# A change to a kernel

A Trainium2 kernel in Tile for eight cores. Each change is traced through the code before it is run; then its result is given, and at the end why.

## The inputs

From the reference program:

~~~python
kernel_name = 'mk_macaron_d1_jaxref_r8_a7ddfe'
_drawn_inputs = setup_float32
def setup_float32(seed: int=0):
    np.random.seed(seed)
    _w = jnp.asarray
    def _L0_attn_setup():
        import jax, jax.numpy as jnp
        import numpy as np
        H = 32
        DN = 128
        DR = 64
        DV = 128
        DQ = DN + DR
        HID = 512
        NEG_INF = -1e+30
        key = jax.random.key(0)
        k0, k1, k2, k3 = jax.random.split(key, 4)
        B, S = (4, 128)
        hidden_states = jax.random.normal(k0, (B, S, HID), dtype=jnp.float32)
        wq = jax.random.normal(k1, (HID, H * DQ), dtype=jnp.float32) * 0.02
        wkv = jax.random.normal(k2, (HID, H * (DN + DV) + DR), dtype=jnp.float32) * 0.02
        wo = jax.random.normal(k3, (H * DV, HID), dtype=jnp.float32) * 0.02
        return {'hidden_states': hidden_states, 'wq': wq, 'wkv': wkv, 'wo': wo}
    _L0_attn_in = _L0_attn_setup()
    def _L0_ffn_setup():
        import jax, jax.numpy as jnp
        import numpy as np
        BATCH, SEQ, D = (2, 256, 512)
        K, TOPK, RANK = (64, 16, 16)
        ALPHA = 32.0
        SCALING = ALPHA / RANK
        key = jax.random.key(0)
        k1, k2, k3, k4 = jax.random.split(key, 4)
        x = jax.random.normal(k1, (BATCH, SEQ, D), dtype=jnp.float32)
        A = jax.random.normal(k2, (K, RANK, D), dtype=jnp.float32) * 0.02
        B = jax.random.normal(k3, (K, D, RANK), dtype=jnp.float32) * 0.02
        Wr = jax.random.normal(k4, (K, D), dtype=jnp.float32) * 0.02
        return {'x': x, 'A': A, 'B': B, 'Wr': Wr}
    _L0_ffn_in = _L0_ffn_setup()
    _d = {'L0_attn_hidden_states': _L0_attn_in['hidden_states'], 'L0_attn_wq': _L0_attn_in['wq'], 'L0_attn_wkv': _L0_attn_in['wkv'], 'L0_attn_wo': _L0_attn_in['wo'], 'L0_ffn_A': _L0_ffn_in['A'], 'L0_ffn_B': _L0_ffn_in['B'], 'L0_ffn_Wr': _L0_ffn_in['Wr']}
    _x0 = _d['L0_attn_hidden_states']
    _d['L0_attn_hidden_states'] = jax.random.normal(jax.random.fold_in(jax.random.key(0), 1), (4, 256, 512), dtype=_x0.dtype)
    del _x0
    return _d
def setup_float32(seed=0):
    import zlib
    import numpy as np
    out = dict(_drawn_inputs(seed))
    spreads = {}
    factors = {'L0_attn_wq': 4.189, 'L0_ffn_A': 2.73, 'L0_ffn_Wr': 2.896}
    for name, (base, spread) in spreads.items():
        noise = np.random.default_rng([zlib.crc32(name.encode()), seed]).standard_normal(out[name].shape)
        drawn = base * np.exp(spread * noise) if base else spread * noise
        out[name] = jnp.asarray(drawn.astype(out[name].dtype))
    for name, factor in factors.items():
        out[name] = (out[name] * factor).astype(out[name].dtype)
    return out
def setup_inputs():
    return {k: jnp.asarray(v).astype(jnp.bfloat16) for k, v in setup_float32(0).items()}
~~~

## The kernel

This version passes the check below.

~~~python
from concourse import mybir, bass
from concourse.libnrt import PhysicalAddress, get_dma_mask_from_physical, logical_to_physical_core_id
BF = mybir.dt.bfloat16
F32 = mybir.dt.float32
AF = mybir.ActivationFunctionType
ALU = mybir.AluOpType
ENG = mybir.EngineType
NEG = -3.0e38
BIG = 1.0e30
H = 16
def input_shard_spec():
    return {
        "L0_attn_hidden_states": (("core_a", "core_b"), "hbm", None),
        "L0_attn_wq": (None, "hbm"),
        "L0_attn_wo": ("hbm", None),
    }
def _phys(arm, rank):
    return logical_to_physical_core_id(arm.logical - arm.logical % 8 + rank, arm.node_id_4, trn_type="TRN2")
def _peer(arm, rank):
    ph = _phys(arm, rank)
    return PhysicalAddress.from_phys(ph, node_id=arm.node_id_4), get_dma_mask_from_physical(arm.pa.phys, ph)
def _engines_to(arm, src, dst):
    return bin(get_dma_mask_from_physical(_phys(arm, src), _phys(arm, dst))).count("1")
def kernel(tc, ins, outs):
    nc = tc.nc
    out = outs[0]
    x_d = ins["L0_attn_hidden_states"]
    wq_d = ins["L0_attn_wq"]
    wkv_d = ins["L0_attn_wkv"]
    wo_d = ins["L0_attn_wo"]
    a_d = ins["L0_ffn_A"]
    b_d = ins["L0_ffn_B"]
    wr_d = ins["L0_ffn_Wr"]
    with tc.sbuf_pool(name="const", bufs=1) as cp, tc.sbuf_pool(name="work", bufs=3) as wp, tc.psum_pool(name="ps", bufs=1) as pa:
        x_sb = cp.tile([128, 512], BF, name="x_sb")
        x1 = cp.tile([128, 512], F32, name="x1")
        x2 = cp.tile([128, 512], F32, name="x2")
        a_sb = cp.tile([128, 8, 512], BF, name="a_sb")
        at = cp.tile([128, 8, 4, 128], BF, name="at")
        b_raw = cp.tile([128, 256, 16], BF, name="b_raw")
        b2 = cp.tile([128, 8, 512], BF, name="b2")
        wr_sb = cp.tile([64, 512], BF, name="wr_sb")
        wrT = cp.tile([128, 4, 64], BF, name="wrT")
        wq = cp.tile([128, 4, H, 192], BF, name="wq")
        wk = cp.tile([128, 4, H * 128], BF, name="wk")
        wv = cp.tile([128, 4, H * 128], BF, name="wv")
        wo = cp.tile([128, H, 512], BF, name="wo")
        ident = cp.tile([128, 128], BF, name="ident")
        mask = cp.tile([128, 384], F32, name="mask")
        epst = cp.tile([128, 1], F32, name="epst")
        xnT = cp.tile([128, 2, 4, 128], BF, name="xnT")
        attnT = cp.tile([128, H, 256], BF, name="attnT")
        part = cp.tile([128, 512], BF, name="part")
        recv = cp.tile([128, 512], BF, name="recv")
        gath = cp.tile([128, 2, 8, 256], BF, name="gath")
        nc.sync.dma_start(out=x_sb[:], in_=x_d.rearrange("o t d -> (o t) d"))
        nc.scalar.dma_start(out=wr_sb[:], in_=wr_d[:, :])
        a_v = a_d.rearrange("k (rh rr) d -> rh k rr d", rh=2)
        for rh in range(2):
            nc.sync.dma_start(out=a_sb[64 * rh:64 * rh + 64], in_=a_v[rh])
        b_v = b_d.rearrange("k (dh d) r -> dh k (d r)", dh=2)
        for dh in range(2):
            nc.sync.dma_start(out=b_raw[64 * dh:64 * dh + 64].rearrange("p d r -> p (d r)"), in_=b_v[dh])
        par_sp = nc.sync.snap(nc.sync.partition_id() % 2)
        par_act = nc.scalar.snap(nc.scalar.partition_id() % 2)
        par_dve = nc.vector.snap(nc.vector.partition_id() % 2)
        wq_v = wq_d.rearrange("(c p) (h e) -> p c h e", p=128, e=192)
        wkv_v = wkv_d.rearrange("(c p) e -> p c e", p=128)
        wo_v = wo_d.rearrange("(h p) e -> p h e", p=128)
        for g in range(4):
            hs = slice(4 * g, 4 * g + 4)
            nc.sync.dma_start(out=wq[:, :, hs, :], in_=wq_v[:, :, hs, :])
            nc.sync.dma_start(out=wk[:, :, 512 * g:512 * g + 512], in_=wkv_v[:, :, bass.ds(par_sp * 2048 + 512 * g, 512)])
            nc.sync.dma_start(out=wv[:, :, 512 * g:512 * g + 512], in_=wkv_v[:, :, bass.ds(par_sp * 2048 + (4096 + 512 * g), 512)])
            nc.sync.dma_start(out=wo[:, hs, :], in_=wo_v[:, hs, :])
        nc.gpsimd.memset(ident[:], 0.0)
        nc.gpsimd.affine_select(out=ident[:], in_=ident[:], compare_op=ALU.not_equal, fill=1.0, base=0,
                                pattern=[[-1, 128]], channel_multiplier=1)
        nc.vector.memset(epst[:], 1e-5)
        nc.scalar.preload_act_table_set("natural_log_exp_and_others")
        nc.gpsimd.memset(gath[:], 0.0)
        nc.gpsimd.memset(mask[:], 0.0)
        for o in (0, 256):
            nc.gpsimd.affine_select(out=mask[:, o:o + 128], in_=mask[:, o:o + 128], compare_op=ALU.is_ge, fill=BIG,
                                    base=0, pattern=[[-1, 128]], channel_multiplier=1)
        def layernorm(dst, src):
            st = wp.tile([128, 6], F32, name="ln_st")
            mv = wp.tile([128, 2], F32, name="ln_mv")
            rs = wp.tile([128, 1], F32, name="ln_rs")
            nc.vector.bn_stats(st[:], src)
            nc.vector.bn_aggr(mv[:], st[:])
            nc.scalar.activation(rs[:], mv[:, 1:2], AF.Ln, bias=epst[:])
            nc.scalar.activation(rs[:], rs[:], AF.Exp, scale=-0.5)
            nc.vector.tensor_scalar(dst, src, mv[:, 0:1], rs[:], op0=ALU.subtract, op1=ALU.mult)
        def transpose_tok(dst, src, copy):
            ps = pa.tile([128, 4, 128], BF, name="ps_x", tag="tr")
            for c in range(4):
                nc.tensor.transpose(ps[:, c, :], src[:, 128 * c:128 * c + 128], ident[:])
            copy(dst, ps[:])
        def route(x_in):
            xn = wp.tile([128, 512], BF, name="xn")
            xt = wp.tile([128, 4, 128], BF, name="xt")
            layernorm(xn[:], x_in)
            transpose_tok(xt[:], xn, nc.vector.tensor_copy)
            pss = pa.tile([128, 64], F32, name="ps_sc", tag="sc", bufs=2)
            for c in range(4):
                nc.tensor.matmul(pss[:], xt[:, c, :], wrT[:, c, :], start=c == 0, stop=c == 3)
            m1 = wp.tile([128, 8], F32, name="m1")
            m2 = wp.tile([128, 8], F32, name="m2")
            s1 = wp.tile([128, 64], F32, name="s1")
            s2 = wp.tile([128, 64], F32, name="s2")
            nm = wp.tile([128, 1], F32, name="nm")
            e = wp.tile([128, 64], F32, name="e")
            g = wp.tile([128, 2, 64], BF, name="g")
            sm = wp.tile([128, 1], F32, name="sm")
            rs = wp.tile([128, 1], F32, name="rs")
            nc.vector.max(m1[:], pss[:])
            nc.vector.tensor_scalar(nm[:], m1[:, 0:1], -1.0, None, op0=ALU.mult)
            nc.vector.match_replace(s1[:], m1[:], pss[:], NEG)
            nc.scalar.activation(e[:], pss[:], AF.Exp, bias=nm[:])
            nc.vector.max(m2[:], s1[:])
            nc.vector.match_replace(s2[:], m2[:], s1[:], NEG)
            nc.vector.scalar_tensor_tensor(g[:, 0, :], s2[:], NEG, e[:], op0=ALU.is_le, op1=ALU.mult, accum_out=sm[:])
            nc.vector.tensor_copy(g[:, 1, :], g[:, 0, :])
            nc.vector.reciprocal(rs[:], sm[:])
            return xt, g, rs
        def gates_T(g):
            psg = pa.tile([128, 128], BF, name="ps_g", tag="acc")
            nc.tensor.transpose(psg[:], g[:].rearrange("p a b -> p (a b)"), ident[:])
            gt = wp.tile([128, 128], BF, name="gt")
            nc.scalar.copy(gt[:], psg[:])
            return gt
        def hidden(xt, gt):
            hg = wp.tile([128, 8, 128], BF, name="hg")
            for q in range(2):
                psh = pa.tile([128, 4, 128], F32, name="ps_h", tag="mm", bufs=2)
                for r in range(4):
                    for c in range(4):
                        nc.tensor.matmul(psh[:, r, :], at[:, 4 * q + r, c, :], xt[:, c, :], start=c == 0, stop=c == 3)
                nc.vector.tensor_tensor(hg[:, 4 * q:4 * q + 4, :], psh[:], gt[:, None, :].broadcast_to([128, 4, 128]), op=ALU.mult)
            return hg
        with tc.collective(replica_groups=[list(range(8))], shared_outs=[xnT[:], recv[:], gath[:]], sems=4) as cc:
            ps = pa.tile([128, 4, 64], BF, name="ps_wr", tag="tr")
            for c in range(4):
                nc.tensor.transpose(ps[:, c, :], wr_sb[:, 128 * c:128 * c + 128], ident[0:64, 0:64])
            nc.vector.tensor_copy(wrT[:], ps[:])
            xt, g, rs = route(x_sb[:])
            for r in range(0, 8, 2):
                ps = pa.tile([128, 2, 4, 128], BF, name="ps_a", tag=("tr", "acc")[r // 2 % 2])
                for rr in range(2):
                    for c in range(4):
                        nc.tensor.transpose(ps[:, rr, c, :], a_sb[:, r + rr, 128 * c:128 * c + 128], ident[:])
                (nc.vector.tensor_copy if r % 4 else nc.scalar.copy)(at[:, r:r + 2], ps[:])
            gt = gates_T(g)
            hg = hidden(xt, gt)
            for r in range(0, 8, 2):
                for dh in range(2):
                    psb = pa.tile([128, 2, 256], F32, name="ps_b", tag=("mm", "sc")[dh], bufs=2)
                    dp = slice(64 * dh, 64 * dh + 64)
                    for rr in range(2):
                        for rh in range(2):
                            nc.tensor.matmul(psb[64 * rh:64 * rh + 64, rr, :], ident[dp, dp], b_raw[dp, :, 8 * rh + r + rr],
                                             start=True, stop=True)
                    (nc.vector.tensor_copy if dh else nc.scalar.copy)(b2[:, r:r + 2, 256 * dh:256 * dh + 256], psb[:])
            pso = pa.tile([128, 512], F32, name="ps_o", tag="mm", bufs=2)
            for r in range(8):
                nc.tensor.matmul(pso[:], hg[:, r, :], b2[:, r, :], start=r == 0, stop=r == 7)
            nc.vector.scalar_tensor_tensor(x1[:], pso[:], rs[:], x_sb[:], op0=ALU.mult, op1=ALU.add)
            xn = wp.tile([128, 512], BF, name="xn")
            layernorm(xn[:], x1[:])
            transpose_tok(xnT[:, bass.ds(par_act, 1), :, :], xn, nc.scalar.copy)
            for arm in tc.SwitchCoreId([ENG.Pool], n=512):
                r = arm.logical % 8
                pe, msk = _peer(arm, r ^ 1)
                cc.remote_dma(xnT[:, r & 1], xnT[:, r & 1], remote_sem=cc.sems[0], pid=pe.pnc,
                              routing_id=pe.rid, dma_engine_mask=msk)
            cc.wait_inc(cc.sems[0], 16, acquire=[xnT[:]])
            pswo = pa.tile([128, 2, 512], F32, name="pswo")
            qT, kT, vT, psV, pn_of, pT_of = {}, {}, {}, {}, {}, {}
            def proj_q(p):
                qT[p] = wp.tile([128, 2, 256], BF, name="qT")
                ps = pa.tile([128, 2, 256], F32, name="ps_q", tag="mm", bufs=2)
                for hh in range(2):
                    for c in range(4):
                        nc.tensor.matmul(ps[:, hh, :], wq[:, c, 2 * p + hh, 0:128], xnT[:, :, c, :], start=c == 0, stop=c == 3)
                nc.scalar.activation(qT[p][:], ps[:], AF.Copy, scale=-(192.0 ** -0.5))
            def proj_k(p):
                kT[p] = wp.tile([128, 2, 256], BF, name="kT")
                ps = pa.tile([128, 2, 256], F32, name="ps_k", tag="mm", bufs=2)
                for hh in range(2):
                    h = 2 * p + hh
                    for c in range(4):
                        nc.tensor.matmul(ps[:, hh, :], wk[:, c, 128 * h:128 * h + 128], xnT[:, :, c, :], start=c == 0, stop=c == 3)
                nc.scalar.copy(kT[p][:], ps[:])
            def proj_v(q, t, part_):
                if part_ == 0:
                    vT[q, t] = wp.tile([128, 512], BF, name=f"v{t}", bufs=2)
                    psV[t] = pa.tile([128, 512], F32, name="ps_v", tag="mm", bufs=2)
                for c in (0, 1) if part_ == 0 else (2, 3):
                    nc.tensor.matmul(psV[t][:], xnT[:, t, c, :], wv[:, c, 512 * q:512 * q + 512], start=c == 0, stop=c == 3)
                if part_:
                    nc.scalar.copy(vT[q, t][:], psV[t][:])
            QS = (slice(0, 128), slice(128, 384))
            def scores(h):
                p, hh = divmod(h, 2)
                pss = pa.tile([128, 384], F32, name="ps_s", tag="sc", bufs=2)
                nc.tensor.matmul(pss[:, 0:128], qT[p][:, hh, 0:128], kT[p][:, hh, 0:128], start=True, stop=True)
                nc.tensor.matmul(pss[:, 128:384], qT[p][:, hh, 128:256], kT[p][:, hh, :], start=True, stop=True)
                mn = wp.tile([128, 2], F32, name="mn")
                su = wp.tile([128, 2], F32, name="su")
                ri = wp.tile([128, 2], F32, name="ri")
                pr = wp.tile([128, 384], BF, name="pr")
                pn = pn_of[h] = wp.tile([128, 384], BF, name="pn")
                for qi, sl in enumerate(QS):
                    nc.vector.tensor_tensor_reduce(pss[:, sl], pss[:, sl], mask[:, sl], 1.0, 3.0e38,
                                                   op0=ALU.add, op1=ALU.min, accum_out=mn[:, qi:qi + 1])
                for qi, sl in enumerate(QS):
                    nc.scalar.activation(pr[:, sl], pss[:, sl], AF.Exp, bias=mn[:, qi:qi + 1], scale=-1.0,
                                         accum_out=su[:, qi:qi + 1])
                nc.vector.reciprocal(ri[:], su[:])
                for qi, sl in enumerate(QS):
                    nc.vector.tensor_scalar(pn[:, sl], pr[:, sl], ri[:, qi:qi + 1], None, op0=ALU.mult)
            def transp(h):
                pst = pa.tile([128, 384], BF, name="ps_t", tag="tr")
                for b in range(3):
                    nc.tensor.transpose(pst[:, 128 * b:128 * b + 128], pn_of[h][:, 128 * b:128 * b + 128], ident[:])
                pT_of[h] = wp.tile([128, 384], BF, name="pT")
                nc.vector.tensor_copy(pT_of[h][:], pst[:])
            def pv(h):
                q, hv = h // 4, (h % 4) * 128
                psa = pa.tile([128, 256], F32, name="ps_at", tag="acc")
                nc.tensor.matmul(psa[:], vT[q, 0][:, hv:hv + 128], pT_of[h][:, 0:256], start=True, stop=False)
                nc.tensor.matmul(psa[:, 128:256], vT[q, 1][:, hv:hv + 128], pT_of[h][:, 256:384], start=False, stop=True)
                nc.vector.tensor_copy(attnT[:, h, :], psa[:])
            def wo_mm(h):
                for t in range(2):
                    nc.tensor.matmul(pswo[:, t, :], attnT[:, h, 128 * t:128 * t + 128], wo[:, h, :], start=h == 0, stop=h == H - 1)
            with tc.manual_schedule(engines={ENG.PE}):
                proj_q(0)
                proj_k(0)
                scores(0)
                proj_v(0, 0, 0)
                proj_v(0, 0, 1)
                scores(1)
                proj_v(0, 1, 0)
                proj_v(0, 1, 1)
                proj_q(1)
                proj_k(1)
                for i in range(H):
                    if i + 2 < H:
                        scores(i + 2)
                    transp(i)
                    p = i // 2 + 2
                    if p < H // 2:
                        (proj_k if i % 2 else proj_q)(p)
                    pv(i)
                    if i // 4 < 3:
                        proj_v(i // 4 + 1, i % 4 // 2, i % 2)
                    if i:
                        wo_mm(i - 1)
                wo_mm(H - 1)
            own = wp.tile([128, 512], F32, name="own")
            nc.scalar.copy(part[:], pswo[:, bass.ds(1 - par_act, 1), :])
            nc.vector.tensor_tensor(own[:], x1[:], pswo[:, bass.ds(par_dve, 1), :], op=ALU.add)
            for arm in tc.SwitchCoreId([ENG.Pool], n=512):
                pe, msk = _peer(arm, arm.logical % 8 ^ 1)
                cc.remote_dma(recv[:], part[:], remote_sem=cc.sems[1], pid=pe.pnc, routing_id=pe.rid, dma_engine_mask=msk)
            cc.wait_inc(cc.sems[1], 16, acquire=[recv[:]])
            nc.vector.tensor_tensor(x2[:], own[:], recv[:], op=ALU.add)
            xt, g, rs = route(x2[:])
            gt = gates_T(g)
            hg = hidden(xt, gt)
            out_v = out.rearrange("b (t p) d -> p (b t) d", p=128)
            for hf in range(2):
                cs = slice(256 * hf, 256 * hf + 256)
                pso = pa.tile([128, 256], F32, name="ps_o", tag="mm", bufs=2)
                for r in range(8):
                    nc.tensor.matmul(pso[:], hg[:, r, :], b2[:, r, cs], start=r == 0, stop=r == 7)
                nc.vector.scalar_tensor_tensor(gath[:, hf, 0, :], pso[:], rs[:], x2[:, cs], op0=ALU.mult, op1=ALU.add)
            for hf in range(2):
                for arm in tc.SwitchCoreId([ENG.Pool], n=512):
                    r = arm.logical % 8
                    if r:
                        pe, msk = _peer(arm, 0)
                        cc.remote_dma(gath[:, hf, r, :], gath[:, hf, 0, :], remote_sem=cc.sems[2 + hf], pid=pe.pnc,
                                      routing_id=pe.rid, dma_engine_mask=msk)
                    else:
                        cc.wait_inc(cc.sems[2 + hf], sum(_engines_to(arm, q, 0) for q in range(1, 8)), acquire=[gath[:, hf]])
            for hf in range(2):
                nc.sync.dma_start(out=out_v[:, :, 256 * hf:256 * hf + 256], in_=gath[:, hf])
~~~

## The check

Each version is built for the chip and then run in the instruction-level simulator with its race detector on. The run must end, and the outputs must be finite and agree with the reference within bounds. A version can fail by a data race, a semaphore race, a deadlock, NaN or inf, wrong values, a read of memory that it has not written, or a refusal by the build. The simulator fills memory that was never written with NaN and refuses most reads of bytes that still belong to an earlier tile. Tile gives a tile its slot at its first write; tiles of one tag take their slots in the order in which the code first writes them, while other ready work may be reordered; a deadlock over slots is found when the kernel is built.

## Change 1, to the kernel above

~~~diff
--- before.py
+++ after.py
@@ -10,9 +10,11 @@
 H = 16
 def input_shard_spec():
     return {
-        "L0_attn_hidden_states": (("core_a", "core_b"), "hbm", None),
+        "L0_attn_hidden_states": (("core_a", "core_b"), None, None),
         "L0_attn_wq": (None, "hbm"),
         "L0_attn_wo": ("hbm", None),
+        "L0_ffn_A": (None, "hbm", None),
+        "L0_ffn_B": (None, None, "hbm"),
     }
 def _phys(arm, rank):
     return logical_to_physical_core_id(arm.logical - arm.logical % 8 + rank, arm.node_id_4, trn_type="TRN2")
@@ -31,14 +33,14 @@
     a_d = ins["L0_ffn_A"]
     b_d = ins["L0_ffn_B"]
     wr_d = ins["L0_ffn_Wr"]
+    NB = 512 * 8 - 4
     with tc.sbuf_pool(name="const", bufs=1) as cp, tc.sbuf_pool(name="work", bufs=3) as wp, tc.psum_pool(name="ps", bufs=1) as pa:
-        x_sb = cp.tile([128, 512], BF, name="x_sb")
-        x1 = cp.tile([128, 512], F32, name="x1")
-        x2 = cp.tile([128, 512], F32, name="x2")
-        a_sb = cp.tile([128, 8, 512], BF, name="a_sb")
-        at = cp.tile([128, 8, 4, 128], BF, name="at")
-        b_raw = cp.tile([128, 256, 16], BF, name="b_raw")
-        b2 = cp.tile([128, 8, 512], BF, name="b2")
+        x_sb = cp.tile([128, 2, 512], BF, name="x_sb")
+        x1h = cp.tile([128, 2, 512], BF, name="x1h")
+        wz = cp.tile([128, 512], BF, name="wz")
+        a_sb = cp.tile([128, 4, 512], BF, name="a_sb")
+        at = [cp.tile([128, 4, 4, 128], BF, name=f"at{i}") for i in range(2)]
+        bt = [cp.tile([128, 512 * 8], BF, name=f"bt{i}") for i in range(2)]
         wr_sb = cp.tile([64, 512], BF, name="wr_sb")
         wrT = cp.tile([128, 4, 64], BF, name="wrT")
         wq = cp.tile([128, 4, H, 192], BF, name="wq")
@@ -48,134 +50,178 @@
         ident = cp.tile([128, 128], BF, name="ident")
         mask = cp.tile([128, 384], F32, name="mask")
         epst = cp.tile([128, 1], F32, name="epst")
+        scr = cp.tile([1, 1], BF, name="scr")
         xnT = cp.tile([128, 2, 4, 128], BF, name="xnT")
-        attnT = cp.tile([128, H, 256], BF, name="attnT")
+        attnT = [cp.tile([128, 256], BF, name=f"attnT{h}") for h in range(H)]
+        part1 = [cp.tile([128, 512], BF, name=f"part1_{i}") for i in range(2)]
+        recv1 = [cp.tile([128, 512], BF, name=f"recv1_{i}") for i in range(2)]
         part = cp.tile([128, 512], BF, name="part")
         recv = cp.tile([128, 512], BF, name="recv")
         gath = cp.tile([128, 2, 8, 256], BF, name="gath")
-        nc.sync.dma_start(out=x_sb[:], in_=x_d.rearrange("o t d -> (o t) d"))
+        nc.gpsimd.memset(ident[:], 0.0)
+        nc.gpsimd.affine_select(out=ident[:], in_=ident[:], compare_op=ALU.not_equal, fill=1.0, base=0,
+                                pattern=[[-1, 128]], channel_multiplier=1)
+        nc.gpsimd.memset(mask[:], 0.0)
+        for o in (0, 256):
+            nc.gpsimd.affine_select(out=mask[:, o:o + 128], in_=mask[:, o:o + 128], compare_op=ALU.is_ge, fill=BIG,
+                                    base=0, pattern=[[-1, 128]], channel_multiplier=1)
+        nc.vector.memset(wz[:], 0.0)
+        nc.vector.memset(epst[:], 1e-5)
+        x_v = x_d.rearrange("o (t p) d -> p (o t) d", p=128)
+        nc.sync.dma_start(out=x_sb[:, 0], in_=x_v[:, 0])
+        nc.scalar.preload_act_table_set("natural_log_exp_and_others")
+        nc.sync.dma_start(out=x_sb[:, 1], in_=x_v[:, 1])
         nc.scalar.dma_start(out=wr_sb[:], in_=wr_d[:, :])
         a_v = a_d.rearrange("k (rh rr) d -> rh k rr d", rh=2)
         for rh in range(2):
             nc.sync.dma_start(out=a_sb[64 * rh:64 * rh + 64], in_=a_v[rh])
-        b_v = b_d.rearrange("k (dh d) r -> dh k (d r)", dh=2)
-        for dh in range(2):
-            nc.sync.dma_start(out=b_raw[64 * dh:64 * dh + 64].rearrange("p d r -> p (d r)"), in_=b_v[dh])
+        b_v = b_d.rearrange("k d r -> k (d r)")
+        for rh in range(2):
+            nc.sync.dma_start(out=bt[0][64 * rh:64 * rh + 64, 0:NB], in_=b_v[:, 4 * rh:4 * rh + NB])
         par_sp = nc.sync.snap(nc.sync.partition_id() % 2)
-        par_act = nc.scalar.snap(nc.scalar.partition_id() % 2)
+        par_pe = nc.tensor.snap(nc.tensor.partition_id() % 2)
         par_dve = nc.vector.snap(nc.vector.partition_id() % 2)
         wq_v = wq_d.rearrange("(c p) (h e) -> p c h e", p=128, e=192)
         wkv_v = wkv_d.rearrange("(c p) e -> p c e", p=128)
         wo_v = wo_d.rearrange("(h p) e -> p h e", p=128)
-        for g in range(4):
+        def load(g, what):
             hs = slice(4 * g, 4 * g + 4)
-            nc.sync.dma_start(out=wq[:, :, hs, :], in_=wq_v[:, :, hs, :])
-            nc.sync.dma_start(out=wk[:, :, 512 * g:512 * g + 512], in_=wkv_v[:, :, bass.ds(par_sp * 2048 + 512 * g, 512)])
-            nc.sync.dma_start(out=wv[:, :, 512 * g:512 * g + 512], in_=wkv_v[:, :, bass.ds(par_sp * 2048 + (4096 + 512 * g), 512)])
-            nc.sync.dma_start(out=wo[:, hs, :], in_=wo_v[:, hs, :])
-        nc.gpsimd.memset(ident[:], 0.0)
-        nc.gpsimd.affine_select(out=ident[:], in_=ident[:], compare_op=ALU.not_equal, fill=1.0, base=0,
-                                pattern=[[-1, 128]], channel_multiplier=1)
-        nc.vector.memset(epst[:], 1e-5)
-        nc.scalar.preload_act_table_set("natural_log_exp_and_others")
-        nc.gpsimd.memset(gath[:], 0.0)
-        nc.gpsimd.memset(mask[:], 0.0)
-        for o in (0, 256):
-            nc.gpsimd.affine_select(out=mask[:, o:o + 128], in_=mask[:, o:o + 128], compare_op=ALU.is_ge, fill=BIG,
-                                    base=0, pattern=[[-1, 128]], channel_multiplier=1)
+            cs = slice(512 * g, 512 * g + 512)
+            if what == "v":
+                nc.sync.dma_start(out=wv[:, :, cs], in_=wkv_v[:, :, bass.ds(par_sp * 2048 + (4096 + 512 * g), 512)])
+            elif what == "q":
+                nc.sync.dma_start(out=wq[:, :, hs, :], in_=wq_v[:, :, hs, :])
+            elif what == "k":
+                nc.sync.dma_start(out=wk[:, :, cs], in_=wkv_v[:, :, bass.ds(par_sp * 2048 + 512 * g, 512)])
+            else:
+                nc.sync.dma_start(out=wo[:, hs, :], in_=wo_v[:, hs, :])
+        for what in "vqk":
+            load(0, what)
         def layernorm(dst, src):
             st = wp.tile([128, 6], F32, name="ln_st")
             mv = wp.tile([128, 2], F32, name="ln_mv")
             rs = wp.tile([128, 1], F32, name="ln_rs")
             nc.vector.bn_stats(st[:], src)
             nc.vector.bn_aggr(mv[:], st[:])
-            nc.scalar.activation(rs[:], mv[:, 1:2], AF.Ln, bias=epst[:])
-            nc.scalar.activation(rs[:], rs[:], AF.Exp, scale=-0.5)
+            nc.gpsimd.tensor_scalar(rs[:], mv[:, 1:2], 1e-5, -0.5, op0=ALU.add, op1=ALU.pow)
             nc.vector.tensor_scalar(dst, src, mv[:, 0:1], rs[:], op0=ALU.subtract, op1=ALU.mult)
-        def transpose_tok(dst, src, copy):
-            ps = pa.tile([128, 4, 128], BF, name="ps_x", tag="tr")
+        def transpose_tok(dst, src, copy, tag="tr"):
+            ps = pa.tile([128, 4, 128], BF, name="ps_x", tag=tag)
             for c in range(4):
                 nc.tensor.transpose(ps[:, c, :], src[:, 128 * c:128 * c + 128], ident[:])
             copy(dst, ps[:])
-        def route(x_in):
-            xn = wp.tile([128, 512], BF, name="xn")
-            xt = wp.tile([128, 4, 128], BF, name="xt")
-            layernorm(xn[:], x_in)
-            transpose_tok(xt[:], xn, nc.vector.tensor_copy)
-            pss = pa.tile([128, 64], F32, name="ps_sc", tag="sc", bufs=2)
-            for c in range(4):
-                nc.tensor.matmul(pss[:], xt[:, c, :], wrT[:, c, :], start=c == 0, stop=c == 3)
+        def topk(pss):
             m1 = wp.tile([128, 8], F32, name="m1")
             m2 = wp.tile([128, 8], F32, name="m2")
             s1 = wp.tile([128, 64], F32, name="s1")
             s2 = wp.tile([128, 64], F32, name="s2")
             nm = wp.tile([128, 1], F32, name="nm")
             e = wp.tile([128, 64], F32, name="e")
-            g = wp.tile([128, 2, 64], BF, name="g")
+            g = wp.tile([128, 64], BF, name="g")
             sm = wp.tile([128, 1], F32, name="sm")
             rs = wp.tile([128, 1], F32, name="rs")
-            nc.vector.max(m1[:], pss[:])
+            nc.vector.max(m1[:], pss)
             nc.vector.tensor_scalar(nm[:], m1[:, 0:1], -1.0, None, op0=ALU.mult)
-            nc.vector.match_replace(s1[:], m1[:], pss[:], NEG)
-            nc.scalar.activation(e[:], pss[:], AF.Exp, bias=nm[:])
+            nc.vector.match_replace(s1[:], m1[:], pss, NEG)
+            nc.scalar.activation(e[:], pss, AF.Exp, bias=nm[:])
             nc.vector.max(m2[:], s1[:])
             nc.vector.match_replace(s2[:], m2[:], s1[:], NEG)
-            nc.vector.scalar_tensor_tensor(g[:, 0, :], s2[:], NEG, e[:], op0=ALU.is_le, op1=ALU.mult, accum_out=sm[:])
-            nc.vector.tensor_copy(g[:, 1, :], g[:, 0, :])
+            nc.vector.scalar_tensor_tensor(g[:], s2[:], NEG, e[:], op0=ALU.is_le, op1=ALU.mult, accum_out=sm[:])
             nc.vector.reciprocal(rs[:], sm[:])
-            return xt, g, rs
-        def gates_T(g):
-            psg = pa.tile([128, 128], BF, name="ps_g", tag="acc")
-            nc.tensor.transpose(psg[:], g[:].rearrange("p a b -> p (a b)"), ident[:])
-            gt = wp.tile([128, 128], BF, name="gt")
-            nc.scalar.copy(gt[:], psg[:])
-            return gt
-        def hidden(xt, gt):
-            hg = wp.tile([128, 8, 128], BF, name="hg")
-            for q in range(2):
-                psh = pa.tile([128, 4, 128], F32, name="ps_h", tag="mm", bufs=2)
-                for r in range(4):
-                    for c in range(4):
-                        nc.tensor.matmul(psh[:, r, :], at[:, 4 * q + r, c, :], xt[:, c, :], start=c == 0, stop=c == 3)
-                nc.vector.tensor_tensor(hg[:, 4 * q:4 * q + 4, :], psh[:], gt[:, None, :].broadcast_to([128, 4, 128]), op=ALU.mult)
-            return hg
-        with tc.collective(replica_groups=[list(range(8))], shared_outs=[xnT[:], recv[:], gath[:]], sems=4) as cc:
-            ps = pa.tile([128, 4, 64], BF, name="ps_wr", tag="tr")
+            return g, rs
+        def router(xt):
+            pss = pa.tile([128, 64], F32, name="ps_sc", tag="sc", bufs=2)
             for c in range(4):
-                nc.tensor.transpose(ps[:, c, :], wr_sb[:, 128 * c:128 * c + 128], ident[0:64, 0:64])
-            nc.vector.tensor_copy(wrT[:], ps[:])
-            xt, g, rs = route(x_sb[:])
-            for r in range(0, 8, 2):
-                ps = pa.tile([128, 2, 4, 128], BF, name="ps_a", tag=("tr", "acc")[r // 2 % 2])
-                for rr in range(2):
-                    for c in range(4):
-                        nc.tensor.transpose(ps[:, rr, c, :], a_sb[:, r + rr, 128 * c:128 * c + 128], ident[:])
-                (nc.vector.tensor_copy if r % 4 else nc.scalar.copy)(at[:, r:r + 2], ps[:])
-            gt = gates_T(g)
-            hg = hidden(xt, gt)
-            for r in range(0, 8, 2):
-                for dh in range(2):
-                    psb = pa.tile([128, 2, 256], F32, name="ps_b", tag=("mm", "sc")[dh], bufs=2)
-                    dp = slice(64 * dh, 64 * dh + 64)
+                nc.tensor.matmul(pss[:], xt[c], wrT[:, c, :], start=c == 0, stop=c == 3)
+            return pss
+        shared = [recv1[0][:], recv1[1][:], recv[:], gath[:], at[1][:], bt[1][:]]
+        with tc.collective(replica_groups=[list(range(8))], shared_outs=shared, sems=6) as cc:
+            def to_peer(pairs, sem):
+                for arm in tc.SwitchCoreId([ENG.Pool], n=512):
+                    pe, msk = _peer(arm, arm.logical % 8 ^ 1)
+                    for dst, src in pairs:
+                        cc.remote_dma(dst, src, remote_sem=cc.sems[sem], pid=pe.pnc, routing_id=pe.rid, dma_engine_mask=msk)
+                cc.wait_inc(cc.sems[sem], 16 * len(pairs), acquire=[dst for dst, _ in pairs])
+            def warm(n):
+                psw = pa.tile([128, 512], F32, name="ps_w", tag="sc", bufs=2)
+                for _ in range(n):
+                    nc.tensor.matmul(psw[:], wz[:, 0:128], wz[:], start=True, stop=True)
+            def gate_T(dst, g):
+                for rh in range(2):
+                    nc.tensor.transpose(dst[64 * rh:64 * rh + 64, :], g[:], ident[:])
+            b_r = [bt[i][:].rearrange("p (d r) -> p r d", r=8) for i in range(2)]
+            with tc.manual_schedule(engines={ENG.PE, ENG.Pool, ENG.SP, ENG.DVE, ENG.Activation}):
+                warm(8)
+                xt = wp.tile([128, 4, 256], BF, name="xt1", bufs=1)
+                xns, mvs = [], []
+                for t in range(2):
+                    st = wp.tile([128, 6], F32, name="ln_st")
+                    mv = wp.tile([128, 2], F32, name="ln_mv")
+                    rs = wp.tile([128, 1], F32, name="ln_rs")
+                    xn = wp.tile([128, 512], BF, name="xn")
+                    nc.vector.bn_stats(st[:], x_sb[:, t])
+                    nc.vector.bn_aggr(mv[:], st[:])
+                    nc.gpsimd.tensor_scalar(rs[:], mv[:, 1:2], 1e-5, -0.5, op0=ALU.add, op1=ALU.pow)
+                    nc.vector.tensor_scalar(xn[:], x_sb[:, t], mv[:, 0:1], rs[:], op0=ALU.subtract, op1=ALU.mult)
+                    xns.append(xn)
+                ps = pa.tile([128, 4, 64], BF, name="ps_wr", tag="mm", bufs=2)
+                for t in range(2):
+                    transpose_tok(xt[:, :, 128 * t:128 * t + 128], xns[t], (nc.scalar.copy, nc.vector.tensor_copy)[t], ("tr", "acc")[t])
+                    if t == 0:
+                        for c in range(4):
+                            nc.tensor.transpose(ps[:, c, :], wr_sb[:, 128 * c:128 * c + 128], ident[0:64, 0:64])
+                        nc.scalar.copy(wrT[:], ps[:])
+                psx1 = pa.tile([128, 2, 512], F32, name="ps_x1", tag="pswo")
+                for t in range(2):
+                    nc.tensor.matmul(psx1[:, t], ident[:], x_sb[:, t], start=True, stop=False)
+                grs, psA = [], []
+                for t in range(2):
+                    grs.append(topk(router([xt[:, c, 128 * t:128 * t + 128] for c in range(4)])[:]))
+                    ps = pa.tile([128, 2, 4, 128], BF, name="ps_a", tag=("tr", "acc")[t])
                     for rr in range(2):
-                        for rh in range(2):
-                            nc.tensor.matmul(psb[64 * rh:64 * rh + 64, rr, :], ident[dp, dp], b_raw[dp, :, 8 * rh + r + rr],
-                                             start=True, stop=True)
-                    (nc.vector.tensor_copy if dh else nc.scalar.copy)(b2[:, r:r + 2, 256 * dh:256 * dh + 256], psb[:])
-            pso = pa.tile([128, 512], F32, name="ps_o", tag="mm", bufs=2)
-            for r in range(8):
-                nc.tensor.matmul(pso[:], hg[:, r, :], b2[:, r, :], start=r == 0, stop=r == 7)
-            nc.vector.scalar_tensor_tensor(x1[:], pso[:], rs[:], x_sb[:], op0=ALU.mult, op1=ALU.add)
-            xn = wp.tile([128, 512], BF, name="xn")
-            layernorm(xn[:], x1[:])
-            transpose_tok(xnT[:, bass.ds(par_act, 1), :, :], xn, nc.scalar.copy)
-            for arm in tc.SwitchCoreId([ENG.Pool], n=512):
-                r = arm.logical % 8
-                pe, msk = _peer(arm, r ^ 1)
-                cc.remote_dma(xnT[:, r & 1], xnT[:, r & 1], remote_sem=cc.sems[0], pid=pe.pnc,
-                              routing_id=pe.rid, dma_engine_mask=msk)
-            cc.wait_inc(cc.sems[0], 16, acquire=[xnT[:]])
-            pswo = pa.tile([128, 2, 512], F32, name="pswo")
+                        for c in range(4):
+                            nc.tensor.transpose(ps[:, rr, c, :], a_sb[:, 2 * t + rr, 128 * c:128 * c + 128], ident[:])
+                    psA.append(ps)
+                for t in range(2):
+                    nc.scalar.copy(at[0][:, 2 * t:2 * t + 2], psA[t][:])
+                hg = wp.tile([128, 4, 256], BF, name="hg1", bufs=1)
+                gt = wp.tile([128, 256], BF, name="gt1", bufs=1)
+                for q in range(2):
+                    psh = pa.tile([128, 2, 256], F32, name="ps_h", tag="mm", bufs=2)
+                    for r in range(2):
+                        for c in range(4):
+                            nc.tensor.matmul(psh[:, r, :], at[0][:, 2 * q + r, c, :], xt[:, c, :], start=c == 0, stop=c == 3)
+                    if q == 0:
+                        psg = pa.tile([128, 256], BF, name="ps_g", tag="tr")
+                        for t in range(2):
+                            gate_T(psg[:, 128 * t:128 * t + 128], grs[t][0])
+                        nc.vector.tensor_copy(gt[:], psg[:])
+                    nc.vector.tensor_tensor(hg[:, 2 * q:2 * q + 2, :], psh[:], gt[:, None, :].broadcast_to([128, 2, 256]), op=ALU.mult)
+                for t in range(2):
+                    pso = pa.tile([128, 512], F32, name="ps_o", tag="sc", bufs=2)
+                    for r in range(4):
+                        nc.tensor.matmul(pso[:], hg[:, r, 128 * t:128 * t + 128], b_r[0][:, r, :], start=r == 0, stop=r == 3)
+                    nc.scalar.activation(part1[t][:], pso[:], AF.Copy, scale=grs[t][1][:])
+                    to_peer([(recv1[t][:], part1[t][:])], t)
+                nc.gpsimd.memset(wo[0:1, 0, 0:1], 0.0)
+                load(0, "o")
+                for g in range(1, 4):
+                    for what in "qkvo":
+                        load(g, what)
+                for t in range(2):
+                    nc.tensor.matmul(psx1[:, t], ident[:], part1[t][:], start=False, stop=False)
+                for t in range(2):
+                    nc.tensor.matmul(psx1[:, t], ident[:], recv1[t][:], start=False, stop=True)
+                    xn = wp.tile([128, 512], BF, name="xn")
+                    layernorm(xn[:], psx1[:, t])
+                    transpose_tok(xnT[:, t], xn, nc.scalar.copy, ("tr", "acc")[t])
+                own = psx1[:, bass.ds(par_dve, 1), :].rearrange("p o d -> p (o d)")
+                nc.vector.tensor_copy(x1h[:, 0], own)
+                nc.vector.tensor_tensor(x1h[:, 1], own, x1h[:, 0], op=ALU.subtract)
+                nc.gpsimd.tensor_copy(scr[:], wo[0:1, H - 1, 0:1])
+                to_peer([(at[1][:], at[0][:]), (bt[1][:, 0:NB], bt[0][:, 0:NB])], 2)
+            pswo = pa.tile([128, 2, 512], F32, name="ps_wo", tag="pswo")
+            ps_peer, ps_own = pswo[:, 0], pswo[:, 1]
             qT, kT, vT, psV, pn_of, pT_of = {}, {}, {}, {}, {}, {}
             def proj_q(p):
                 qT[p] = wp.tile([128, 2, 256], BF, name="qT")
@@ -231,21 +277,25 @@
                 psa = pa.tile([128, 256], F32, name="ps_at", tag="acc")
                 nc.tensor.matmul(psa[:], vT[q, 0][:, hv:hv + 128], pT_of[h][:, 0:256], start=True, stop=False)
                 nc.tensor.matmul(psa[:, 128:256], vT[q, 1][:, hv:hv + 128], pT_of[h][:, 256:384], start=False, stop=True)
-                nc.vector.tensor_copy(attnT[:, h, :], psa[:])
-            def wo_mm(h):
-                for t in range(2):
-                    nc.tensor.matmul(pswo[:, t, :], attnT[:, h, 128 * t:128 * t + 128], wo[:, h, :], start=h == 0, stop=h == H - 1)
-            with tc.manual_schedule(engines={ENG.PE}):
+                nc.vector.tensor_copy(attnT[h][:], psa[:])
+            def wo_peer(h):
+                nc.tensor.matmul(ps_peer, attnT[h][:, bass.ds(par_pe * -128 + 128, 128)], wo[:, h, :], start=h == 0, stop=h == H - 1)
+            def wo_own(h):
+                nc.tensor.matmul(ps_own, attnT[h][:, bass.ds(par_pe * 128, 128)], wo[:, h, :], start=False, stop=False)
+            with tc.manual_schedule(engines={ENG.PE, ENG.Pool, ENG.SP}):
+                LATE = 8
+                proj_v(0, 0, 0)
+                proj_v(0, 0, 1)
                 proj_q(0)
                 proj_k(0)
                 scores(0)
-                proj_v(0, 0, 0)
-                proj_v(0, 0, 1)
-                scores(1)
                 proj_v(0, 1, 0)
                 proj_v(0, 1, 1)
+                scores(1)
                 proj_q(1)
                 proj_k(1)
+                for i in range(2):
+                    nc.tensor.matmul(ps_own, ident[:], x1h[:, i], start=i == 0, stop=False)
                 for i in range(H):
                     if i + 2 < H:
                         scores(i + 2)
@@ -253,38 +303,62 @@
                     p = i // 2 + 2
                     if p < H // 2:
                         (proj_k if i % 2 else proj_q)(p)
+                    elif i >= H - 4:
+                        wo_own(LATE + i - (H - 4))
                     pv(i)
                     if i // 4 < 3:
                         proj_v(i // 4 + 1, i % 4 // 2, i % 2)
                     if i:
-                        wo_mm(i - 1)
-                wo_mm(H - 1)
-            own = wp.tile([128, 512], F32, name="own")
-            nc.scalar.copy(part[:], pswo[:, bass.ds(1 - par_act, 1), :])
-            nc.vector.tensor_tensor(own[:], x1[:], pswo[:, bass.ds(par_dve, 1), :], op=ALU.add)
-            for arm in tc.SwitchCoreId([ENG.Pool], n=512):
-                pe, msk = _peer(arm, arm.logical % 8 ^ 1)
-                cc.remote_dma(recv[:], part[:], remote_sem=cc.sems[1], pid=pe.pnc, routing_id=pe.rid, dma_engine_mask=msk)
-            cc.wait_inc(cc.sems[1], 16, acquire=[recv[:]])
-            nc.vector.tensor_tensor(x2[:], own[:], recv[:], op=ALU.add)
-            xt, g, rs = route(x2[:])
-            gt = gates_T(g)
-            hg = hidden(xt, gt)
-            out_v = out.rearrange("b (t p) d -> p (b t) d", p=128)
-            for hf in range(2):
-                cs = slice(256 * hf, 256 * hf + 256)
-                pso = pa.tile([128, 256], F32, name="ps_o", tag="mm", bufs=2)
-                for r in range(8):
-                    nc.tensor.matmul(pso[:], hg[:, r, :], b2[:, r, cs], start=r == 0, stop=r == 7)
-                nc.vector.scalar_tensor_tensor(gath[:, hf, 0, :], pso[:], rs[:], x2[:, cs], op0=ALU.mult, op1=ALU.add)
-            for hf in range(2):
-                for arm in tc.SwitchCoreId([ENG.Pool], n=512):
-                    r = arm.logical % 8
-                    if r:
-                        pe, msk = _peer(arm, 0)
-                        cc.remote_dma(gath[:, hf, r, :], gath[:, hf, 0, :], remote_sem=cc.sems[2 + hf], pid=pe.pnc,
-                                      routing_id=pe.rid, dma_engine_mask=msk)
-                    else:
-                        cc.wait_inc(cc.sems[2 + hf], sum(_engines_to(arm, q, 0) for q in range(1, 8)), acquire=[gath[:, hf]])
-            for hf in range(2):
-                nc.sync.dma_start(out=out_v[:, :, 256 * hf:256 * hf + 256], in_=gath[:, hf])
+                        wo_peer(i - 1)
+                        if i - 1 < LATE:
+                            wo_own(i - 1)
+                wo_peer(H - 1)
+                nc.scalar.copy(part[:], ps_peer)
+                to_peer([(recv[:], part[:])], 3)
+                for h in range(LATE + 4, H):
+                    wo_own(h)
+                nc.tensor.matmul(ps_own, ident[:], recv[:], start=False, stop=True)
+                warm(8)
+                xn = wp.tile([128, 512], BF, name="xn")
+                xt = wp.tile([128, 4, 128], BF, name="xt2", bufs=1)
+                layernorm(xn[:], ps_own)
+                x2 = wp.tile([128, 512], F32, name="x2", bufs=1)
+                nc.scalar.copy(x2[:], ps_own)
+                transpose_tok(xt[:], xn, nc.vector.tensor_copy)
+                pss = router([xt[:, c, :] for c in range(4)])
+                g, rs = topk(pss[:])
+                hs = wp.tile([128, 8, 128], BF, name="hs", bufs=1)
+                psg = pa.tile([128, 128], BF, name="ps_g2", tag="acc")
+                gt = wp.tile([128, 128], BF, name="gt2", bufs=1)
+                for q in range(2):
+                    psh = pa.tile([128, 4, 128], F32, name="ps_h2", tag="mm", bufs=2)
+                    for r in range(4):
+                        for c in range(4):
+                            nc.tensor.matmul(psh[:, r, :], at[q][:, r, c, :], xt[:, c, :], start=c == 0, stop=c == 3)
+                    nc.scalar.copy(hs[:, 4 * q:4 * q + 4], psh[:])
+                gate_T(psg, g)
+                nc.vector.tensor_copy(gt[:], psg[:])
+                hg = wp.tile([128, 8, 128], BF, name="hg2", bufs=1)
+                for q in range(4):
+                    nc.vector.tensor_tensor(hg[:, 2 * q:2 * q + 2, :], hs[:, 2 * q:2 * q + 2, :],
+                                            gt[:, None, :].broadcast_to([128, 2, 128]), op=ALU.mult)
+                out_v = out.rearrange("b (t p) d -> p (b t) d", p=128)
+                for hf in range(2):
+                    cs = slice(256 * hf, 256 * hf + 256)
+                    pso = pa.tile([128, 256], F32, name="ps_o2", tag="mm", bufs=2)
+                    for r in range(8):
+                        nc.tensor.matmul(pso[:], hg[:, r, :], b_r[r // 4][:, r % 4, cs], start=r == 0, stop=r == 7)
+                    nc.vector.scalar_tensor_tensor(gath[:, hf, 0, :], pso[:], rs[:], x2[:, cs], op0=ALU.mult, op1=ALU.add)
+                for hf in range(2):
+                    for arm in tc.SwitchCoreId([ENG.Pool], n=512):
+                        r = arm.logical % 8
+                        if r:
+                            pe, msk = _peer(arm, 0)
+                            cc.remote_dma(gath[:, hf, r, :], gath[:, hf, 0, :], remote_sem=cc.sems[4 + hf], pid=pe.pnc,
+                                          routing_id=pe.rid, dma_engine_mask=msk)
+                        else:
+                            cc.wait_inc(cc.sems[4 + hf], sum(_engines_to(arm, q, 0) for q in range(1, 8)), acquire=[gath[:, hf]])
+                for hf in range(2):
+                    for arm in tc.SwitchCoreId([ENG.SP], n=512):
+                        if arm.logical % 8 == 0:
+                            nc.sync.dma_start(out=out_v[:, :, 256 * hf:256 * hf + 256], in_=gath[:, hf])
~~~

### Trace

1. The diff, hunk by hunk.
 - `input_shard_spec`: tokens are no longer split over "hbm" (256 per core). `L0_ffn_A` and `L0_ffn_B` are split by rank, 8 per core.
 - Tiles: `x_sb` [128,2,512], `x1h`, `wz`, `a_sb` [128,4,512], pairs `at` and `bt`, `scr`, sixteen `attnT`, `part1`/`recv1`. `x1`, `b_raw`, `b2` go.
 - Prologue: memsets move up, the memset of `gath` goes, the loads become `load(g, what)`, and `par_pe` is new.
 - `layernorm` takes its power on gpsimd. `topk`, `router`, `gate_T`, `warm`, `to_peer` are new.
 - First FFN: both token blocks with 8 ranks; partial sums exchanged on sems 0 and 1; `psx1` under tag "pswo"; `at`/`bt` exchanged on sem 2.
 - Attention: `wo_peer`/`wo_own` with `LATE = 8`, the residual put through PE.
 - Tail: `recv` on sem 3, second FFN over `at[q]` and `b_r`, gather on sems 4 and 5, output DMA only in the rank-0 arm.

2. Rank layout. Is the shift of 4 in `b_v[:, 4 * rh:4 * rh + NB]` consistent? Locally B is [64,512,8], so a row has 4096 elements and NB = 4092. For rh=0, position d*8+r holds rank r; for rh=1 the source is d*8+r+4, rank 4+r. `a_v` puts rank 4*rh+rr on rows 64*rh+k at index rr, the same pairing. `b_r[0][:, r, :]` with r=0..3 reaches 511*8+3 = 4091, the last element written. The four unwritten elements are at r=4..7 of d=511 and are never indexed. The line `range(4)` closes it.

3. First FFN, shapes. `xt` is [128,4,256]; `transpose_tok` writes [128,4,128] at 128t. `psh` is [128,2,256] F32, exactly 2 KiB. Group r=1 begins with start and clears the bank's bits, but r=0 has finished its four matmuls by then, so its data stays. `gate_T` writes two 64x128 transposes at partitions 0 and 64, which are legal column tiles, and in bf16 with even unit-step runs. `g` [128,64] gives 64 output rows. Both halves of `gt` are filled, as the (rh,k) row order needs.

4. PSUM banks: tr 1, acc 1, sc 2, mm 2, pswo 2, in all 8. `psx1` and `pswo` share a tag with one buffer. Can the second be written while the first is needed? Its first write is the `ps_own` matmul with `x1h[:, 0]`, behind `proj_k(1)`. The last readers of `psx1` are the two DVE instructions that write `x1h`; they wait for nothing that `pswo` makes. No cycle.

5. Slots in the first manual block, where each of five engines runs in code order. Tag sc: `psw`, score 0, score 1, `pso` 0, `pso` 1. `psw` has no reader and frees after its matmuls; the scores free after max, match_replace and Exp. Tag tr: `ps_x`, `ps_a`, `psg`, `ps_x`; acc: `ps_x`, `ps_a`, `ps_x`. Could ACT block PE? ACT order is xt copy, wrT copy, Exp 0, Exp 1, at copy 0, at copy 1, part1, xnT copies. PE writes both `ps_a` before it reads `at[0]`, and Exp 1 needs score 1, which PE issues before the `ps_a` of t=1. DVE's copy of `gt` needs `psg`, whose slot waits for at copy 0. Each wait points backwards in the code, so there is no deadlock.

6. Accumulation in `psx1`. Each t has its own bank: start with x, later `part1[t]`, then `recv1[t]` with stop. No other start touches those banks in between, so by the Trainium skill's page on PSUM the bits remain set and the adds happen. The layernorm reads after the stop. On the two cores the order of own and peer parts differs, a rounding difference only.

7. Semaphores. `to_peer` sends on sem 0 or 1 and waits for 16. For sem 2 there are two DMAs and a wait of 16*2 = 32. May an early count stand for the wrong transfer? The Trainium skill's DMA page warns of shared semaphores when an intermediate value is awaited; here the wait asks for the whole sum of both, so it cannot pass early. Sem 3 has one transfer; 4 and 5 are for the gather, one per hf. `sems=6` covers 0..5.

8. Pool order: power 0, power 1, send and wait on sem 0, on sem 1, memset of `wo[0:1, 0, 0:1]`, two powers, `scr` copy, send and wait on sem 2. The SP load of `wo` follows the memset through a write-after-write, and the `scr` copy follows the last load of `wo`. SP waits for Pool, then Pool for SP, each at a later instruction; no loop. Across cores both send before they wait, on each semaphore in the same order.

9. Received memory. `at[1]` and `bt[1]` are in `shared`, are never written locally, and are acquired as `at[1][:]` and `bt[1][:, 0:NB]`. Reads come in the tail, `at[q]` and `b_r[r // 4]`, at most element 4091. The sources `at[0]`, `bt[0]`, `part1`, `part` are not rewritten after their send.

10. Attention heads. `wo_own`: i=1..8 give h=0..7; i=12..15 (p=8 and up) give h=8..11; the last loop gives 12..15. Each head once. At i=12, head 8 was finished by `pv(8)` four trips earlier. `wo_peer` gives 0..14, then 15. Offsets: par 0 own 0, peer 128; par 1 own 128, peer 0; all inside 256. The residual x1 enters as bf16 high plus low part, some 16 bits. `ps_own` starts only at i=0 of the `x1h` pair; `ps_peer` lies in the other bank with its own start.

11. Operands. Is DVE given two PSUM tensors anywhere? `tensor_tensor(x1h[:, 1], own, x1h[:, 0])` has one. The gpsimd power reads `mv` in SBUF, not PSUM. Whether Pool's tensor_scalar takes `ALU.pow` the Trainium skill does not say. The ACT scale `grs[t][1][:]` is a [128,1] F32 in SBUF, a legal pointer operand. `tensor_scalar` with PSUM source has SBUF scalars.

12. Tail. `warm(8)` uses sc after the scores are freed. `x2` is copied by ACT while DVE reads the same bank; Tile orders engines by bank. `ps_h2` takes both mm slots, ACT frees both, `ps_o2` follows. `rs` has three buffers, and the third `topk` takes the third slot. Core 1 has ranks 8..15 in index 0 and 0..7 in index 1, but A and B are paired by the same q, so the sum over ranks is unchanged.

13. `gath` without its memset. Who writes what the output DMA reads? On rank 0, slot 0 comes from DVE and 1..7 from the seven peers under the acquire of `gath[:, hf]`. Other ranks would read unwritten slots, but `if arm.logical % 8 == 0` keeps their DMA out. Earlier those ranks stored mostly zeros, so their copy of `out` cannot have been what was compared. How the builder accounts for a DMA in only one SP arm is not in the printed lines.

14. Space: consts come to about 135 KiB per partition, work to some 30 to 40 KiB, far below 208 KiB.

15. Weighing. No fault has been followed to a failure. The riskiest new access is the read of `b_r[1]` and `at[1]`, closed by `cc.wait_inc(cc.sems[sem], 16 * len(pairs), ...)` and NB reaching exactly 4091. What remains is builder acceptance of the single-arm output DMA, of switches inside manual schedules and of Pool's power. The forecast is a pass.

Verdict before the run: it passes the check (chance of passing: 80 in 100).

### Result

The version was refused by the build.

~~~text
AssertionError: tensor_scalar on nc.gpsimd: op0=add and op1=pow must each be one of bypass, add, subtract, mult, max, min, is_equal, is_gt, is_ge, is_le, is_lt, the Pool engine's TENSOR_SCALAR op set (neuron-cc: NCC_IXCG966 "Instruction engine check failed (Pool)"; a bit-vector op pair is a Vector-engine-only form there, NCC_IBIR766). not_equal and the bit-vector ops run on nc.vector.tensor_scalar; divide, pow, mod and abs_max on neither engine's tensor_scalar
~~~

## Trying a fix

The message refuses `op0=add` with `op1=pow` in a `tensor_scalar` on `nc.gpsimd`: `pow` is outside the Pool set, and the message adds that neither engine's `tensor_scalar` takes it. Change 1 set this off by replacing the Ln and Exp activations with `nc.gpsimd.tensor_scalar(rs[:], mv[:, 1:2], 1e-5, -0.5, op0=ALU.add, op1=ALU.pow)`. The same line stands twice, in `layernorm` and in the first block's inline normalisation, so both need mending. The repair must supply (variance + 1e-5) to the power -0.5 without `pow` in a `tensor_scalar`. Moving the line to `nc.vector` would be refused too. The former pair computes exp(-0.5 * ln(variance + 1e-5)) on ScalarE; `epst` is still set to 1e-5, and `natural_log_exp_and_others` is still preloaded. The rest of the change stays.

~~~diff
--- before.py
+++ after.py
@@ -104,5 +104,6 @@
             nc.vector.bn_stats(st[:], src)
             nc.vector.bn_aggr(mv[:], st[:])
-            nc.gpsimd.tensor_scalar(rs[:], mv[:, 1:2], 1e-5, -0.5, op0=ALU.add, op1=ALU.pow)
+            nc.scalar.activation(rs[:], mv[:, 1:2], AF.Ln, bias=epst[:])
+            nc.scalar.activation(rs[:], rs[:], AF.Exp, scale=-0.5)
             nc.vector.tensor_scalar(dst, src, mv[:, 0:1], rs[:], op0=ALU.subtract, op1=ALU.mult)
         def transpose_tok(dst, src, copy, tag="tr"):
@@ -162,5 +163,6 @@
                     nc.vector.bn_stats(st[:], x_sb[:, t])
                     nc.vector.bn_aggr(mv[:], st[:])
-                    nc.gpsimd.tensor_scalar(rs[:], mv[:, 1:2], 1e-5, -0.5, op0=ALU.add, op1=ALU.pow)
+                    nc.scalar.activation(rs[:], mv[:, 1:2], AF.Ln, bias=epst[:])
+                    nc.scalar.activation(rs[:], rs[:], AF.Exp, scale=-0.5)
                     nc.vector.tensor_scalar(xn[:], x_sb[:, t], mv[:, 0:1], rs[:], op0=ALU.subtract, op1=ALU.mult)
                     xns.append(xn)
~~~

Both `pow` instructions are gone, and their replacements are forms that the passing kernel used with the same operands. In the first manual block the activations follow `bn_aggr` and precede the copies that need their result, so ScalarE gains no backward wait; no tile is added. The main risk is a second fault that the refusal hid: the switches under `manual_schedule`, the one-armed output DMA, or the register offsets on PE. A pass remains the likelier result. Chance of passing: 77 in 100.

The patched version passed the check.

The run confirms that the patched version builds and passes the simulator check; it was not run on a chip. The patch cures the fault for the check, since the unsupported operation is gone. It gives up one part of the change, the power on Pool, which returns to ScalarE. "Both `pow` instructions are gone" miscounts: two lines are gone, which the trace of the kernel turns into five instructions. Neither hunk was tested alone.

## Why change 1 failed

The rule comes from the message: both ops of a Pool `tensor_scalar` must belong to that engine's set for the instruction, and having one of them there is not enough. Before the change these lines were protected because the power was taken by two ScalarE activations, a logarithm and an exponential, and Pool issued no `tensor_scalar` at all.

On a chip. The build refuses this version, so no program exists and nothing reaches a chip.

The trace in hindsight. Step 11 left the deciding question open. It singled out the exact opcode, asked whether Pool's `tensor_scalar` takes `ALU.pow`, and moved on. Step 15 listed it among the remaining acceptance questions, yet the forecast was still a pass at 80. Treating an unanswered question as near-permission was the unchecked assumption.

The diff showed where to look: it removes `AF.Ln` and `AF.Exp` from `layernorm` and introduces `ALU.pow`, an op the passing kernel uses nowhere, on an engine that issued no `tensor_scalar` there.

Step 8 is false in part. It places a wait on sems 0, 1 and 2 in Pool's order. By default `cc.wait_inc` executes nothing and holds no engine; later accesses of the `acquire=` buffers wait. Its claim of no loop does not need those waits.

Other counts hold on recounting: 4091 as last element read, 16*2 = 32 on sem 2, eight PSUM banks, each `wo_own` head once.

To carry over. When a change moves arithmetic to another engine with an opcode the passing kernel never used there, check that opcode against that engine's op set for that instruction; here Pool's `tensor_scalar` takes `add` but not `pow`, and an unanswered question of this kind should lower the forecast sharply.
